# GroupNorm attention block, then depthwise convolution, LayerNorm and GELU MLP

A Trainium2 kernel in raw Bass, and a series of changes to it. Each change is traced through the code, then its result is given.

The kernel normalises two images by groups, runs eight-head attention on each, adds the residual, and then applies a second group norm, a 7x7 depthwise convolution, a layer norm and a GELU MLP. Queries and keys are split into three bf16 parts in `part` and stacked into `qs` and `ks` by SP DMAs, some of them through `parts_dram`. For each of the 16 heads TensorE computes scores into `sm`, VectorE takes row maxima, GpSimd splits them into bf16 parts, ScalarE exponentiates the scores in `st`, and TensorE accumulates into `pv`. `maxima_plan` spreads the score tiles over the heads, ahead of the exponentials that need them. Every engine runs its own instruction stream, and counting semaphores are the only order between them.

## The inputs

The reference program's inputs, by name, type and shape:

~~~text
x: float32 [2, 128, 32, 32]
L0_conv_Wq: float32 [8, 16, 16]
L0_conv_bq: float32 [8, 16]
L0_conv_Wk: float32 [8, 16, 16]
L0_conv_bk: float32 [8, 16]
L0_conv_Wv: float32 [8, 16, 16]
L0_conv_bv: float32 [8, 16]
L0_conv_Wp: float32 [8, 16, 16]
L0_conv_bp: float32 [8, 16]
L1_conv_conv_w: float32 [128, 1, 7, 7]
L1_conv_conv_b: float32 [128]
L1_conv_ln_g: float32 [128]
L1_conv_ln_b: float32 [128]
L1_conv_w1: float32 [128, 512]
L1_conv_b1: float32 [512]
L1_conv_w2: float32 [512, 128]
L1_conv_b2: float32 [128]
~~~

## The kernel

This version passes the check below. Parts that the changes do not touch are left out, as marked.

~~~python
from contextlib import ExitStack
import concourse.bass as bass
from concourse import mybir
F32 = mybir.dt.float32
BF16 = mybir.dt.bfloat16
ACT = mybir.ActivationFunctionType
ALU = mybir.AluOpType
AX = mybir.AxisListType
P = 128
B = 2
HEADS, D = 8, 16
SIDE = 32
N = SIDE * SIDE
T = B * HEADS
NT = N // P
HALF = N // 2
PARTS = 3
STACK = 6 * D
ROWS = STACK + PARTS
Q_ORDER = (0, 1, 2, 0, 1, 0)
K_ORDER = (0, 0, 0, 1, 1, 2)
SCALE = float(D) ** -0.5
VW = 32
PR = 4
KS = 7
PAD = KS // 2
WIDE = SIDE + 2 * PAD
PADDED = WIDE * WIDE
SHIFTS = 4
CG = P // SHIFTS
GROUPS = P // CG
SPAN = 2
TAPS = GROUPS * KS * SPAN
HID = 4 * P
FC = HID // P
PE_RUNS = (6, 8)
DVE_TAPS = (14, 12)
PE_TAPS = tuple(n // SPAN * KS + n % SPAN * SHIFTS for n in PE_RUNS)
PE_ROWS = tuple(-(-n // SPAN) for n in PE_RUNS)
ALONE = 8
POOL_TAPS = tuple(KS * KS - PE_TAPS[b] - DVE_TAPS[b] for b in range(B))
PIECES = ((0, 0, N), (1, 0, HALF), (1, HALF, N))
TOP = SIDE // 2 + PAD
GN_EPS = 1e-5
LN_EPS = 1e-6
(C_GROUP, C_WQ, C_WK) = range(0, 3 * P, P)
(V_BQ, V_BK, V_BP, V_CB, V_G, V_B, V_B2, V_B1) = range(3 * P, 3 * P + 8)
C_SOON = V_B1 + FC
(C_WV, C_WP, C_ID, C_CENTRE, C_MEAN, C_ONES, C_MASK) = range(C_SOON, C_SOON + 7 * P, P)
C_TAPS = C_MASK + CG
C_CONV = C_TAPS + TAPS
C_END = C_CONV + KS * KS
FINISH = HEADS + 1
OT_AT = 128
LAG = 3
def maxima_plan():
    tiles = [(s, i) for s in range(T) for i in range(NT)]
    first = [tiles.pop(0) for _ in range(2 * NT - LAG)]
    counts = [[1] * NT for _ in range(T)]
    counts[FINISH] = [1] * LAG + [0, 0, 1, 2, 1]
    for t in range(FINISH + 1, FINISH + 5):
        counts[t][NT - 1] = 2
    return first, [[[tiles.pop(0) for _ in range(n) if tiles] for n in head] for head in counts]
def turned(t):
    return LAG + 3 if t == FINISH + 1 else LAG + 2
def build(nc, x, wpack, bvrow, ones3, w1, w2, out):
    parts_dram = nc.dram_tensor("parts_dram", (2, B, PARTS, HEADS, D, N), BF16, kind="Internal").ap()
    pad_dram = nc.dram_tensor("pad_dram", (B, P, PADDED + SHIFTS), F32, kind="Internal").ap()
    first_tiles, plan = maxima_plan()
    with ExitStack() as ctx:
        def sb(name, shape, dt=F32):
            return ctx.enter_context(nc.sbuf_tensor(name, shape, dt))
        def sem(name):
            return ctx.enter_context(nc.semaphore(name))
# ... lines 75 to 77 left out
        bv = sb("bv", [1, P])
        rest = sb("rest", [P, 2, N])
        part = sb("part", [P, 2, PARTS, N], BF16)
        qs = sb("qs", [P, T * N], BF16)
        ks = sb("ks", [P, T * N], BF16)
# ... lines 83 to 86 left out
        mlast = sb("mlast", [P, 2, NT])
        mparts = sb("mparts", [P, 2, PARTS * NT], BF16)
        mrows = sb("mrows", [PARTS * NT, 2, P], BF16)
        idb = sb("idb", [P, P], BF16)
        u = sb("u", [P, 2, 2 * P])
# ... lines 92 to 111 left out
        ps = ctx.enter_context(nc.psum_tensor("ps", [P, 8, HALF], F32))
# ... lines 113 to 137 left out
        def var_out(k):
            return sm[0][:, 0:quarter(k)] if k == 0 else pv[:, P * k:P * k + quarter(k)]
        def scale_out(k):
            return sm[1] if k == 0 else mi
        def quarter(k):
            return (PIECES[k][2] - PIECES[k][1]) // 4
        def tiles(k):
            return (PIECES[k][2] - PIECES[k][1]) // P
        def var_turned(k):
            return sm[0][:, HALF:HALF + NT] if k == 0 else pv[:, 3 * P + NT * k:3 * P + NT * k + tiles(k)]
# ... lines 148 to 151 left out
        def vec(c, n=1):
            return w[:, c:c + n]
        def image(tile):
            return tile.rearrange("p (a c) -> p a c", c=SIDE)
        def window(k, tap):
            _, lo, hi = PIECES[k]
            dy, dx = tap // KS, tap % KS
            return xpad[:, 0:PADDED].rearrange("p (a c) -> p a c", c=WIDE)[
                :, lo // SIDE + dy:hi // SIDE + dy, dx:dx + SIDE]
        def weight(tap):
            return w[:, C_CONV + tap:C_CONV + tap + 1]
        made = {}
        def S(name, b=None):
            full = name if b is None else f"{name}_{b}"
            if full not in made:
                made[full] = sem(full)
            return made[full]
# ... lines 169 to 182 left out
        def later(t, n):
            return not isinstance(t, int) or t >= n
        def gn_stats(v, n, source, arrived):
            stats, chan, _, _, _, _, _ = gn_tiles[n]
            for c in range(2):
                v.wait_ge(*arrived(c))
                nc.vector.bn_stats(stats[:, 6 * c:6 * c + 6],
                                   source[:, c * HALF:(c + 1) * HALF]).then_inc(S("gn_stats"), 1)
            v.wait_ge(S("gn_stats"), 2 * n + 2)
            nc.vector.bn_aggr(chan[:, :], stats[:, :]).then_inc(S("gn_chan"), 1)
# ... lines 193 to 202 left out
        def gn_vareps(v, n):
            v.wait_ge(S("gn_var"), n + 1)
            nc.vector.tensor_scalar(gn_tiles[n][4][:, :], mi[:, 2 * n + 1:2 * n + 2], GN_EPS, None, ALU.add)\
                .then_inc(S("gn_ve"), 1)
        def gn_apply(v, n, source, dest, done):
            rs, mean = gn_tiles[n][5:7]
            v.wait_ge(S("gn_rstd"), n + 1)
            if len(dest.shape) == 2:
                nc.vector.tensor_scalar(dest, source, mean[:, 0:1], rs[:, 0:1],
                                        ALU.subtract, ALU.mult).then_inc(done, 1)
            else:
                for c in range(2):
                    rows = slice(c * SIDE // 2, (c + 1) * SIDE // 2)
                    nc.vector.tensor_scalar(dest[:, rows, :], image(source)[:, rows, :], mean[:, 0:1], rs[:, 0:1],
                                            ALU.subtract, ALU.mult).then_inc(done, 1)
        def gn_pe_mean(t, n):
            t.wait_ge(S("gn_chan"), n + 1)
            nc.tensor.matmul(mi[:, 2 * n:2 * n + 1], group, gn_tiles[n][1][:, 0:1], start=True, stop=True)\
                .then_inc(S("gn_mean"), 1)
        def gn_pe_var(t, n):
            t.wait_ge(S("gn_spread"), n + 1)
            nc.tensor.matmul(mi[:, 2 * n + 1:2 * n + 2], group, gn_tiles[n][3][:, :], start=True, stop=True)\
                .then_inc(S("gn_var"), 1)
        def gn_pool(g, n):
            ve, rs = gn_tiles[n][4:6]
            g.wait_ge(S("gn_ve"), n + 1)
            nc.gpsimd.tensor_tensor(rs[:, :], ve[:, :], power[:, 0:1], ALU.pow).then_inc(S("gn_rstd"), 1)
        @block.sync
        def _(sp):
            def send_parts(b, n):
                for i in range(2):
                    sp.wait_ge(S(f"part{i}{n}", b), 1)
                    sp.dma_start(parts_dram[i, b, n].rearrange("h d n -> (h d) n"),
                                 part[:, i, n, :]).then_inc(S(f"sent{i}{n}", b), 16)
            def stack_head(b, n):
                for i, (order, dst) in enumerate(((Q_ORDER, qs), (K_ORDER, ks))):
                    sp.wait_ge(S(f"part{i}{n}", b), 1)
                    for g in range(STACK // D):
                        if order[g] == n:
                            sp.dma_start(dst[g * D:(g + 1) * D, 0:N], part[0:D, i, n, :])\
                                .then_inc(S("stack_head", n), 16)
            def fetch_stack(b, n, lo, hi, done):
                for i, (order, dst) in enumerate(((Q_ORDER, qs), (K_ORDER, ks))):
                    sp.wait_ge(S(f"sent{i}{n}", b), 16)
                    for g in range(STACK // D):
                        if order[g] == n:
                            sp.dma_start(
                                dst[g * D:(g + 1) * D, (b * HEADS + lo) * N:(b * HEADS + hi) * N]
                                .rearrange("d (h n) -> d h n", n=N),
                                parts_dram[i, b, n, lo:hi].rearrange("h d n -> d h n")).then_inc(done, 16)
            sp.dma_start(xs[:, 0, :], x[0]).then_inc(S("x", 0), 16)
            sp.dma_start(w[:, 0:C_SOON], wpack[:, 0:C_SOON]).then_inc(S("w_soon"), 16)
            sp.dma_start(xs[:, 1, :], x[1]).then_inc(S("x", 1), 16)
            sp.dma_start(w[:, C_SOON:C_END], wpack[:, C_SOON:C_END]).then_inc(S("w"), 16)
            sp.dma_start(bv[:, :], bvrow).then_inc(S("bv"), 16)
            sp.dma_start(ks[STACK:ROWS, :], ones3).then_inc(S("kones"), 16)
            for n in range(PARTS):
                stack_head(0, n)
                send_parts(0, n)
            for n in range(PARTS):
                fetch_stack(0, n, 1, 2, S("stack_second"))
            for n in range(PARTS):
                fetch_stack(0, n, 2, HEADS, S("stack", 0))
            sp.dma_start(w1s[:, :], w1).then_inc(S("w12"), 16)
            sp.dma_start(w2s[:, :, :], w2.rearrange("(f p) c -> p f c", p=P)).then_inc(S("w12"), 16)
            def row_max(s, r):
                sp.wait_ge(mt_done, s + 1)
                sp.dma_start(qs[STACK:ROWS, bass.ds(s * N, N)].rearrange("r (i p) -> r i p", p=P),
                             mrows[:, r, :]).then_inc(s_mrow[r], 16)
            def replicate(b):
                ends = (0, TOP * WIDE, (SIDE + PE_ROWS[b] - 1) * WIDE)
                for h in range(2):
                    lo, hi = ends[h], ends[h + 1]
                    sp.wait_ge(S("xpad", b), h + 1)
                    sp.dma_start(pad_dram[b, :, lo + h * (SHIFTS - 1):hi + SHIFTS - 1],
                                 xpad[:, lo + h * (SHIFTS - 1):hi + SHIFTS - 1]).then_inc(S(f"pad_sent{h}", b), 16)
                for h in range(2):
                    lo, hi = ends[h], ends[h + 1]
                    sp.wait_ge(S(f"pad_sent{h}", b), 16)
                    if b:
                        sp.wait_ge(S("conv0", b - 1), 1)
                        sp.wait_ge(S("conv1", b - 1), 1)
                    for s in range(SHIFTS):
                        sp.dma_start(xr[s * CG:(s + 1) * CG, :, lo:hi],
                                     pad_dram[b, :, lo + s:hi + s].rearrange("(g c) n -> c g n", c=CG))\
                            .then_inc(S(f"rep{h}", b), 16)
            send_parts(1, 0)
            for s in range(3):
                row_max(s, s % 2)
            send_parts(1, 1)
            row_max(3, 1)
            row_max(4, 0)
            send_parts(1, 2)
            for n in range(PARTS):
                fetch_stack(1, n, 0, HEADS, S("stack", 1))
            row_max(5, 1)
            with sp.Fori(3, T // 2 - 1) as pair:
                row_max(2 * pair, 0)
                row_max(2 * pair + 1, 1)
            replicate(0)
            for s in range(T - 2, T):
                row_max(s, s % 2)
            replicate(1)
            for k, (b, lo, hi) in enumerate(PIECES):
# ... lines 307 to 310 left out
        def _(g):
# ... lines 312 to 327 left out
            def split_max(s, r):
                if later(s, 2):
                    g.wait_ge(mt_ready, s - 1)
                g.wait_ge(max_done, NT * s + NT)
                hi, mid, lo = (mparts[:, r, n * NT:(n + 1) * NT] for n in range(PARTS))
                nc.gpsimd.tensor_tensor(hi, zeros[:, :], mx[:, r, :], ALU.subtract).then_inc(m_step, 1)
                g.wait_ge(m_step, 5 * s + 1)
# ... lines 335 to 362 left out
            def add_products(h, lo, hi):
                for k in range(max(lo, 1), min(hi, POOL_TAPS[1])):
                    m = (POOL_TAPS[1] - 1) * h + k - 1
                    g.wait_ge(S("act_product", 1), POOL_TAPS[1] * h + k + 1)
                    if m:
                        g.wait_ge(S("pool_tap", 1), m)
                    half = acc_pool[:, h * HALF:(h + 1) * HALF]
                    nc.gpsimd.tensor_tensor(half, half, product[:, m % 2 * HALF:(m % 2 + 1) * HALF], ALU.add)\
                        .then_inc(S("pool_tap", 1), 1)
            def ln_pow(k):
                g.wait_ge(S("ln_ve"), k + 1)
                nc.gpsimd.tensor_tensor(rstd[:, k, 0:tiles(k)], vareps[:, k, 0:tiles(k)], power[:, 0:tiles(k)],
                                        ALU.pow).then_inc(S("ln_rstd"), 1)
            with g.Fori(1, (FINISH + 1) // 2 + 1) as pair:
                split_max(2 * pair, 0)
                split_max(2 * pair + 1, 1)
            gn_pool(g, B)
            split_max(FINISH + 3, 0)
            conv_taps(0, 2)
            for s in range(FINISH + 4, T):
                split_max(s, s % 2)
                conv_taps(3 * (s - FINISH - 4) + 2, 3 * (s - FINISH - 4) + 5)
            conv_taps(3 * (T - FINISH - 4) + 2, POOL_TAPS[0])
            ln_pow(0)
            gn_pool(g, B + 1)
# ... lines 388 to 393 left out
        def _(a):
# ... lines 395 to 398 left out
            def values(b):
                a.wait_ge(S("projv", b), 1)
                for c in range(2):
                    for j in range(4):
                        last = nc.scalar.activation(
                            va[:, :].rearrange("p (t j v) -> p j t v", j=NT, v=VW)
                            [:, 4 * c + j, b * HEADS:(b + 1) * HEADS, 0:D],
                            st[c][:, j * P:(j + 1) * P].rearrange("p (h d) -> p h d", d=D), ACT.Copy)
                last.then_inc(S("va", b), 1)
            for i in range(2):
                a.wait_ge(S(f"proj{i}", 0), 1)
                nc.scalar.activation(part[:, i, 0, :], sm[i], ACT.Identity, bias=vec(V_BQ + i)).then_inc(S(f"part{i}0", 0), 1)
            values(0)
            for i in range(2):
                a.wait_ge(S(f"proj{i}", 1), 1)
                a.wait_ge(S("stack_head", 0), 16 * 6)
                a.wait_ge(S(f"sent{i}0", 0), 16)
                nc.scalar.activation(part[:, i, 0, :], projected[1][i], ACT.Identity, bias=vec(V_BQ + i))\
                    .then_inc(S(f"part{i}0", 1), 1)
                a.wait_ge(S(f"part{i}2", 0), 1)
                nc.scalar.activation(rest[:, i, :], projected[1][i], ACT.Identity, bias=vec(V_BQ + i))\
                    .then_inc(S(f"copied{i}"), 1)
            values(1)
            def copy_max(s, r):
                a.wait_ge(mt_ready, s + 1)
                if later(s, 2):
                    a.wait_ge(s_mrow[r], (s - r) * 8)
                nc.scalar.activation(mrows[:, r, :], mt, ACT.Copy).then_inc(mt_done, 1)
            def copy_u(t, r):
                a.wait_ge(pv_done, NT * t + NT)
                if later(t, 2):
                    a.wait_ge(ot_ready, t - 1)
                nc.scalar.activation(u[:, r, :], pv[:, 0:2 * P], ACT.Copy).then_inc(u_ready, 1)
            def head(t, r, turn=LAG + 2, also={}):
                for j in range(NT):
                    for c in range(2):
                        a.wait_ge(st_ready, 2 * NT * t + (2 * j + c + 1))
                        if c == 0 and not (isinstance(t, int) and NT * t + j < PR):
                            a.wait_ge(pv_done, NT * t + (j - PR + 1))
                        nc.scalar.activation(pr[:, j % PR, c * HALF:(c + 1) * HALF], st[c], ACT.Exp,
                                             scale=SCALE).then_inc(exp_done, 1)
                    if j == 0 and later(t, 1):
                        copy_u(t - 1, 1 - r)
                    if j == turn:
                        copy_max(t + 1, 1 - r)
                    if j in also:
                        also[j]()
            def copy_oc():
                a.wait_ge(S("ot_T", 0), 1)
                nc.scalar.activation(oc[:, 0, :], sm[0], ACT.Copy).then_inc(S("oc", 0), 1)
            copy_max(0, 0)
            head(0, 0)
            head(1, 1)
            with a.Fori(1, FINISH // 2) as pair:
                head(2 * pair, 0)
                head(2 * pair + 1, 1)
            for t in range(FINISH - 1, T - 2):
                head(t, t % 2, turned(t), also={LAG: copy_oc} if t == FINISH else {})
            def ln_square(k):
                b, lo, hi = PIECES[k]
                a.wait_ge(S("centred"), k + 1)
                nc.scalar.activation(sq[b][:, lo:hi], centred[:, lo:hi], ACT.Square).then_inc(S("sq"), 1)
                nc.scalar.activation(yc[b][:, lo:hi], centred[:, lo:hi], ACT.Copy).then_inc(S("yc"), 1)
            def gelus(k, first=0, end=FC):
                b, lo, hi = PIECES[k]
                for f in range(first, end):
                    a.wait_ge(S("hid"), FC * k + f + 1)
                    a.wait_ge(S("b1"), 1)
                    nc.scalar.activation(hid[b][:, f, lo:hi], sm[f % 2][:, lo:hi], ACT.Gelu,
                                         bias=b1s[:, f:f + 1]).then_inc(S("gelu"), 1)
            def first_products(lo, hi):
                for m in range(lo, min(hi, POOL_TAPS[0] - ALONE)):
                    tap = PE_TAPS[0] + DVE_TAPS[0] + ALONE + m
                    a.wait_ge(S("xpad", 0), 2)
                    a.wait_ge(S("pool_tap", 0), ALONE + max(m - 1, 0))
                    nc.scalar.activation(image(products[m % 2]), window(0, tap), ACT.Copy, scale=weight(tap))\
                        .then_inc(S("act_product", 0), 1)
            def half_products(h, lo, hi):
                for k in range(lo, min(hi, POOL_TAPS[1])):
# ... lines 478 to 487 left out
                    nc.scalar.activation(image(dest), window(1 + h, tap), ACT.Copy, scale=weight(tap))\
                        .then_inc(S("act_product", 1), 1)
            head(T - 2, 0, also={j: lambda m=j - 1: first_products(m, m + 1) for j in range(1, NT)})
            head(T - 1, 1, None, also={3: lambda: ln_square(0)})
            copy_u(T - 1, 1)
            a.wait_ge(S("ot_T", 1), 1)
            nc.scalar.activation(oc[:, 1, 0:HALF], lower[:, 0:HALF], ACT.Copy).then_inc(S("oc", 1), 1)
            gelus(0)
            half_products(0, 0, POOL_TAPS[1])
# ... lines 497 to 504 left out
        def _(v):
            def split_rest(i):
                v.wait_ge(S(f"proj{i}", 0), 1)
                v.wait_ge(S(f"part{i}0", 0), 1)
                nc.vector.scalar_tensor_tensor(out=rest[:, i, :], in0=sm[i], scalar=vec(V_BQ + i),
                                               in1=part[:, i, 0, :], op0=ALU.add, op1=ALU.subtract)\
                    .then_inc(S(f"rest{i}", 0), 1)
            def split_copied(i):
                v.wait_ge(S(f"copied{i}"), 1)
                v.wait_ge(S(f"part{i}0", 1), 1)
                nc.vector.tensor_tensor(rest[:, i, :], rest[:, i, :], part[:, i, 0, :], ALU.subtract)\
                    .then_inc(S(f"rest{i}", 1), 1)
            def split_mid(b, i):
                v.wait_ge(S(f"rest{i}", b), 1)
                if b:
                    v.wait_ge(S(f"sent{i}1", b - 1), 16)
                nc.vector.tensor_copy(part[:, i, 1, :], rest[:, i, :]).then_inc(S(f"part{i}1", b), 1)
            def split_low(b, i):
                v.wait_ge(S(f"part{i}1", b), 1)
                if b:
                    v.wait_ge(S(f"sent{i}2", b - 1), 16)
                nc.vector.tensor_tensor(part[:, i, 2, :], rest[:, i, :], part[:, i, 1, :], ALU.subtract)\
                    .then_inc(S(f"part{i}2", b), 1)
            gn_stats(v, 0, xs[:, 0, :], lambda c: (S("x", 0), 16))
            gn_spread(v, 0)
            gn_vareps(v, 0)
            gn_apply(v, 0, xs[:, 0, :], xn[:, 0, :], S("xn", 0))
            gn_stats(v, 1, xs[:, 1, :], lambda c: (S("x", 1), 16))
            gn_spread(v, 1)
            v.wait_ge(S("w_soon"), 16)
            split_rest(0)
            gn_vareps(v, 1)
            split_rest(1)
            for i in range(2):
                split_mid(0, i)
            gn_apply(v, 1, xs[:, 1, :], xn[:, 1, :], S("xn", 1))
            for i in range(2):
                split_low(0, i)
            def maxima(s, r, i):
                v.wait_ge(s_ready, NT * s + (i + 1))
                if i == 0 and later(s, 2):
                    v.wait_ge(m_step, 5 * s - 5)
                nc.vector.tensor_reduce(mx[:, r, i:i + 1], sm[i % 2], AX.X, ALU.max).then_inc(max_done, 1)
            def normalise(t, r):
                v.wait_ge(ot_ready, t + 1)
                nc.vector.reciprocal(rden[:, r, :, :], otp[:, :, :, D]).then_inc(rd_ready, 1)
                v.wait_ge(rd_ready, t + 1)
                nc.vector.tensor_tensor(
                    ot[:, :, bass.ds(t * D, D)].rearrange("p (q k) d -> p q k d", k=2),
                    otp[:, :, :, 0:D],
                    rden[:, r, :, :].rearrange("p q (k a) -> p q k a", a=1).broadcast_to([P, 4, 2, D]), ALU.mult).then_inc(ot_done, 1)
            def head(t, r, also={}):
                for i in range(NT):
                    if isinstance(t, int):
                        for s, n in plan[t][i]:
                            maxima(s, s % 2, n)
                    elif i < LAG:
                        maxima(t + 1, 1 - r, NT - LAG + i)
                    else:
                        maxima(t + 2, r, i - LAG)
                    if i == 3 and later(t, 1):
                        normalise(t - 1, 1 - r)
                    if i in also:
                        also[i]()
            def residual():
                v.wait_ge(S("projp", 0), 1)
                nc.vector.scalar_tensor_tensor(out=x1[:, 0, :], in0=sm[1], scalar=vec(V_BP), in1=xs[:, 0, :],
                                               op0=ALU.add, op1=ALU.add).then_inc(S("x1", 0), 1)
            inner = xpad[:, 0:PADDED].rearrange("p (a c) -> p a c", c=WIDE)[:, PAD:PAD + SIDE, PAD:PAD + SIDE]
            def conv_taps(k, lo, hi=None):
# ... lines 575 to 577 left out
                for n in range(lo, DVE_TAPS[b] if hi is None else min(hi, DVE_TAPS[b])):
                    tap = PE_TAPS[b] + n
                    if n == 0:
                        v.wait_ge(S("xpad", b), 2)
                        if b == 0:
                            v.wait_ge(st_ready, 2 * NT * (HEADS + 1))
                        nc.vector.tensor_scalar(sums, window(k, tap), weight(tap), vec(V_CB), ALU.mult, ALU.add)\
                            .then_inc(S("dve_tap", b), 1)
# ... lines 586 to 600 left out
            def ln_copy(k):
                v.wait_ge(S("ln_var"), k + 1)
                nc.vector.tensor_copy(variance[:, k, 0:quarter(k)], var_out(k)).then_inc(S("ln_row"), 1)
            def ln_eps(k):
                v.wait_ge(S("ln_turned"), k + 1)
                nc.vector.tensor_scalar(vareps[:, k, 0:tiles(k)], var_turned(k), LN_EPS, None, ALU.add)\
                    .then_inc(S("ln_ve"), 1)
# ... lines 608 to 616 left out
            def ln_apply(k):
                b, lo, hi = PIECES[k]
                v.wait_ge(S("scale"), k + 1)
                v.wait_ge(S("yc"), k + 1)
                nc.vector.tensor_tensor(yn[:, b, lo:hi], yc[b][:, lo:hi], scale_out(k)[:, 0:hi - lo], ALU.mult)\
                    .then_inc(S("yn"), 1)
            def output(k):
                b, lo, hi = PIECES[k]
                v.wait_ge(S("mlp"), k + 1)
                nc.vector.scalar_tensor_tensor(out=fin[b][:, lo:hi], in0=mlp_out[:, lo:hi], scalar=vec(V_B2),
                                               in1=x1[:, b, lo:hi], op0=ALU.add, op1=ALU.add).then_inc(S("fin"), 1)
            for s, i in first_tiles:
                maxima(s, s, i)
            def split_more(i):
                split_copied(i)
                split_mid(1, i)
            head(0, 0, {4: lambda: split_more(0)})
            head(1, 1, {4: lambda: split_more(1)})
            head(2, 0, {4: lambda: split_low(1, 0)})
            head(3, 1, {4: lambda: split_low(1, 1)})
            with v.Fori(2, FINISH // 2) as pair:
                head(2 * pair, 0)
                head(2 * pair + 1, 1)
            def apply_mid():
                v.wait_ge(S("xpad0"), 1)
                gn_apply(v, B, x1[:, 0, :], inner, S("xpad", 0))
            also = {FINISH: {LAG + 1: residual},
                    FINISH + 1: {4: lambda: gn_stats(v, B, x1[:, 0, :], lambda c: (S("x1", 0), 1))},
                    FINISH + 2: {0: lambda: gn_spread(v, B), 2: lambda: gn_vareps(v, B), 4: apply_mid}}
            for t in range(FINISH - 1, T - 2):
                head(t, t % 2, also.get(t, {}))
            v.wait_ge(S("w12"), 32)
            nc.vector.tensor_scalar(w1g[:, :], w1s[:, :], vec(V_G), None, ALU.mult).then_inc(S("w1g"), 1)
# ... lines 650 to 664 left out
            for c in range(2):
                v.wait_ge(S("projp", 1), c + 1)
                cols = slice(c * HALF, (c + 1) * HALF)
                nc.vector.scalar_tensor_tensor(out=x1[:, 1, cols], in0=lower[:, cols], scalar=vec(V_BP),
                                               in1=xs[:, 1, cols], op0=ALU.add, op1=ALU.add).then_inc(S("x1", 1), 1)
            gn_stats(v, B + 1, x1[:, 1, :], lambda c: (S("x1", 1), c + 1))
            gn_spread(v, B + 1)
            gn_vareps(v, B + 1)
# ... lines 673 to 696 left out
        def _(t_):
            def project(b, i):
                t_.wait_ge(S("xn", b), 1)
                if b:
                    t_.wait_ge(S("va", 0), 1)
                    t_.wait_ge(S("gn_ve"), B)
                for c in range(2):
                    last = nc.tensor.matmul(projected[b][i][:, c * HALF:(c + 1) * HALF], vec(C_WQ + i * P, P),
                                            xn[:, b, c * HALF:(c + 1) * HALF], start=True, stop=True)
                last.then_inc(S(f"proj{i}", b), 1)
            def project_v(b, lo, hi):
                t_.wait_ge(S("bv"), 16)
                t_.wait_ge(S("w"), 16)
                if b:
                    t_.wait_ge(S("copied0"), 1)
                for j in range(lo, hi):
                    o = st[j // 4][:, (j % 4) * P:(j % 4 + 1) * P]
                    nc.tensor.matmul(o, xn[:, b, j * P:(j + 1) * P], vec(C_WV, P), start=True, stop=False)
                    last = nc.tensor.matmul(o, ones[0:1, :], bv[:, :], start=False, stop=True)
                if hi == NT:
                    last.then_inc(S("projv", b), 1)
            def keep_busy(n):
                for _ in range(n):
                    nc.tensor.matmul(pv, warm[:, 0:P], warm[:, :], start=True, stop=True)
            t_.wait_ge(S("warm"), 1)
            keep_busy(10)
            t_.wait_ge(S("w_soon"), 16)
            gn_pe_mean(t_, 0)
            keep_busy(2)
            gn_pe_var(t_, 0)
            keep_busy(5)
            project(0, 0)
            gn_pe_mean(t_, 1)
            project(0, 1)
            gn_pe_var(t_, 1)
            project_v(0, 0, NT)
            project(1, 0)
            project(1, 1)
            project_v(1, 0, 4)
            def scores(s, i):
                if NT * s + i >= 2:
                    t_.wait_ge(max_done, NT * s + (i - 1))
                if (s, i) == (FINISH + 2, 0):
                    t_.wait_ge(S("oc", 0), 1)
                if (s, i) == (FINISH + 2, 1):
                    t_.wait_ge(S("x1", 0), 1)
                for c in range(2):
                    last = nc.tensor.matmul(sm[i % 2][:, c * HALF:(c + 1) * HALF],
                                            qs[0:STACK, bass.ds(s * N + i * P, P)],
                                            ks[0:STACK, bass.ds(s * N + c * HALF, HALF)], start=True, stop=True)
                last.then_inc(s_ready, 1)
            def turn_max(s, r):
                t_.wait_ge(m_step, 5 * s + 5)
                if later(s, 1):
                    t_.wait_ge(mt_done, s)
                if later(s, 2):
                    t_.wait_ge(ot_done, s - 1)
                nc.tensor.transpose(mt, mparts[:, r, :], idb[:, :]).then_inc(mt_ready, 1)
            def turn_u(t, r):
                t_.wait_ge(u_ready, t + 1)
                t_.wait_ge(mt_done, min(t + 2, T))
                if t == FINISH + 1:
                    t_.wait_ge(S("gn_ve"), B + 1)
                if later(t, 1):
# ... lines 761 to 765 left out
            def scores_t(t, j):
                for c in range(2):
                    if not (isinstance(t, int) and 2 * NT * t + 2 * j + c < 2):
                        t_.wait_ge(exp_done, 2 * NT * t + (2 * j + c - 1))
                    nc.tensor.matmul(st[c], ks[0:ROWS, bass.ds(t * N + j * P, P)],
                                     qs[0:ROWS, bass.ds(t * N + c * HALF, HALF)],
                                     start=True, stop=True).then_inc(st_ready, 1)
            def times_v(t, r, j):
# ... lines 774 to 781 left out
                last.then_inc(pv_done, 1)
            def head(t, r, turn=LAG + 2, also=()):
                for j in range(NT):
                    if j == 0:
                        t_.wait_ge(s_mrow[r], (t - r) * 8 + 16)
                    scores_t(t, j)
                    if j:
                        times_v(t, r, j - 1)
                    elif t:
                        times_v(t - 1, 1 - r, NT - 1)
                    if j == turn:
                        turn_max(t + 1, 1 - r)
                    if j == 3 and t:
                        turn_u(t - 1, 1 - r)
                    for step, function, *given in also:
                        if step == j:
                            function(*given)
                    for s, i in plan[t][j]:
                        scores(s, i)
            def finish_turn():
                t_.wait_ge(ot_done, HEADS)
                t_.wait_ge(max_done, NT * (FINISH + 2) - 1)
                for i in range(NT):
                    last = nc.tensor.transpose(sm[0][:, i * P:(i + 1) * P], ot[:, i, 0:P], ident)
                last.then_inc(S("ot_T", 0), 1)
            def finish_project():
                t_.wait_ge(S("oc", 0), 1)
                t_.wait_ge(max_done, NT * (FINISH + 2))
                for c in range(2):
                    last = nc.tensor.matmul(sm[1][:, c * HALF:(c + 1) * HALF], vec(C_WP, P),
                                            oc[:, 0, c * HALF:(c + 1) * HALF], start=True, stop=True)
                last.then_inc(S("projp", 0), 1)
            def mid_mean():
                t_.wait_ge(mt_done, FINISH + 3)
                t_.wait_ge(ot_done, FINISH + 1)
                gn_pe_mean(t_, B)
            for i in range(2):
                t_.wait_ge(S(f"rest{i}", 0), 1)
                t_.wait_ge(S(f"part{i}0", 0), 1)
            for n in range(PARTS):
                t_.wait_ge(S("stack_head", n), 32 * (PARTS - n))
            t_.wait_ge(S("idb"), 1)
            for s, i in first_tiles:
                if (s, i) == (1, 0):
                    t_.wait_ge(S("stack_second"), 16 * 12)
                scores(s, i)
                if s == 0 and 1 <= i <= 4:
                    project_v(1, i + 3, i + 4)
                if (s, i) == (1, 2):
                    t_.wait_ge(S("copied1"), 1)
                    turn_max(0, 0)
            t_.wait_ge(S("kones"), 16)
            t_.wait_ge(S("va", 1), 1)
            also = {FINISH: [(LAG, finish_turn), (LAG + 2, finish_project)],
                    FINISH + 2: [(0, mid_mean), (2, gn_pe_var, t_, B)]}
            for t in range(T - 2):
                if t == 0:
                    t_.wait_ge(S("stack", 0), 16 * 12)
                if t == HEADS - 3:
                    t_.wait_ge(S("stack", 1), 16 * 12)
                head(t, t % 2, turned(t), also.get(t, ()))
            def conv(b, half, lo, hi):
                if lo == 0:
                    t_.wait_ge(S(f"rep{half}", b), 16 * SHIFTS)
                for m in range(lo, hi):
                    dy, e = m // SPAN, m % SPAN
                    at = (dy + half * SIDE // 2) * WIDE + e * SHIFTS
                    for g in range(GROUPS):
                        rows = xr[:, g, at:at + SIDE // 2 * WIDE].rearrange("p (a c) -> p a c", c=WIDE)
                        last = nc.tensor.matmul(conv_out[g * CG:(g + 1) * CG, half * HALF:(half + 1) * HALF],
                                                wt[:, g * KS * SPAN + m, :], rows[:, :, 0:SIDE],
                                                start=(m == 0), stop=(m == PE_RUNS[b] - 1))
                if hi == PE_RUNS[b]:
                    last.then_inc(S(f"conv{half}", b), 1)
            def first_bias():
                t_.wait_ge(S("w12"), 32)
                t_.wait_ge(S("wt"), 1)
                t_.wait_ge(max_done, NT * T)
                for f in range(FC):
                    last = nc.tensor.matmul(sm[1][:, f:f + 1], w1s[:, f * P:(f + 1) * P], vec(V_B), start=True, stop=True)
                last.then_inc(S("lnb"), 1)
            def banks(k):
                _, lo, hi = PIECES[k]
                return [slice(c, c + HALF) for c in range(lo, hi, HALF)]
            def centre_out(k):
                b = PIECES[k][0]
                t_.wait_ge(S("y"), k + 1)
                t_.wait_ge(S("b1"), 1)
                for cols in banks(k):
                    last = nc.tensor.matmul(centred[:, cols], centre, y[b][:, cols], start=True, stop=True)
                last.then_inc(S("centred"), 1)
# ... lines 873 to 882 left out
            def ln_turn(k):
                t_.wait_ge(S("ln_row"), k + 1)
                for n in range(quarter(k) // P):
                    last = nc.tensor.matmul(var_turned(k).rearrange("p (q n) -> p q n", n=quarter(k) // P)[:, :, n],
                                            variance[:, k, n * P:(n + 1) * P], ident[:, 0:P:VW],
                                            start=True, stop=True)
                last.then_inc(S("ln_turned"), 1)
            def ln_scale(k):
                t_.wait_ge(S("diag"), k + 1)
                t_.wait_ge(*((S("yn"), 2) if k == 2 else (S("yc"), k + 1)))
                for c in range(len(banks(k))):
                    last = nc.tensor.matmul(scale_out(k)[:, c * HALF:(c + 1) * HALF], ones,
                                            diag[:, c * HALF:(c + 1) * HALF], start=True, stop=True)
                last.then_inc(S("scale"), 1)
            def mlp(k, f, c=None):
                b = PIECES[k][0]
                if f == 0:
                    t_.wait_ge(S("yn"), k + 1)
                    t_.wait_ge(S("w1g"), 1)
                elif f >= 2:
                    t_.wait_ge(S("gelu"), FC * k + f - 1)
                for n, cols in enumerate(banks(k)):
                    if c is None or c == n:
                        last = nc.tensor.matmul(sm[f % 2][:, cols], w1g[:, f * P:(f + 1) * P],
                                                yn[:, b, cols], start=True, stop=True)
                if c != 0:
                    last.then_inc(S("hid"), 1)
            def mlp_down(k, f):
                b = PIECES[k][0]
                t_.wait_ge(S("gelu"), FC * k + f + 1)
                if f == 0:
                    if k:
                        t_.wait_ge(S("fin"), 1)
                    else:
                        t_.wait_ge(S("x1", 1), 2)
                for cols in banks(k):
                    last = nc.tensor.matmul(mlp_out[:, cols], w2s[:, f, :], hid[b][:, f, cols],
                                            start=(f == 0), stop=(f == FC - 1), skip_group_check=True)
                if f == FC - 1:
                    last.then_inc(S("mlp"), 1)
            units = PE_RUNS[0]
            head(T - 2, 0, also=[(0, first_bias)]
                 + [(1 + n * 7 // (2 * units), conv, 0, n // units, n % units, n % units + 1) for n in range(2 * units)])
            head(T - 1, 1, None,
                 also=[(2, centre_out, 0), (3, ln_var, 0), (4, ln_turn, 0), (7, ln_scale, 0)])
            times_v(T - 1, 1, NT - 1)
            turn_u(T - 1, 1)
            mlp(0, 0, 0)
            t_.wait_ge(ot_done, T)
            for i in range(NT):
                last = nc.tensor.transpose(lower[:, i * P:(i + 1) * P], ot[:, i, P:2 * P], ident)
                if i % (NT // 2) == NT // 2 - 1:
                    last.then_inc(S("ot_T", 1), 1)
            mlp(0, 0, 1)
            for c, done in enumerate((S("oc", 1), S("oc_low"))):
                t_.wait_ge(done, 1)
                nc.tensor.matmul(lower[:, c * HALF:(c + 1) * HALF], vec(C_WP, P), oc[:, 1, c * HALF:(c + 1) * HALF],
                                 start=True, stop=True).then_inc(S("projp", 1), 1)
            mlp(0, 1)
            mlp(0, 2, 0)
            gn_pe_mean(t_, B + 1)
            mlp(0, 2, 1)
            gn_pe_var(t_, B + 1)
            mlp(0, 3)
            for f in range(FC):
                mlp_down(0, f)
            units = PE_RUNS[1]
            conv(1, 0, 0, units)
            conv(1, 1, 0, 1)
            centre_out(1)
            conv(1, 1, 1, 3)
            ln_var(1)
            conv(1, 1, 3, 4)
            ln_turn(1)
            conv(1, 1, 4, 7)
            ln_scale(1)
            conv(1, 1, 7, units)
            mlp(1, 0)
            mlp(1, 1)
            centre_out(2)
            mlp(1, 2)
            ln_var(2)
            mlp(1, 3)
            ln_turn(2)
            for f in range(0, FC - 1):
                mlp_down(1, f)
            ln_scale(2)
            for f in range(FC - 1, FC):
                mlp_down(1, f)
            mlp(2, 0)
            mlp(2, 1)
            for f in range(2, FC):
                mlp(2, f)
                mlp_down(2, f - 2)
            for f in range(2, FC):
                mlp_down(2, f)
    return nc
def kernel(**inputs):
# ... lines 981 to 983 left out
    def get(name):
        return np.ascontiguousarray(inputs[name])
    def heads_on_diagonal(m):
        full = np.zeros((P, P), m.dtype)
        for h in range(HEADS):
            full[h * D:(h + 1) * D, h * D:(h + 1) * D] = m[h].T
        return full
# ... lines 991 to 994 left out
    mask = np.tile(np.eye(CG, dtype=f32), (SHIFTS, 1))
# ... lines 996 to 1017 left out
    args = [nc.dram_tensor(n, a.shape, mybir.dt.from_np(a.dtype), kind="ExternalInput").ap()
            for n, a in arrays.items()]
    out = nc.dram_tensor("out", (B, P, N), F32, kind="ExternalOutput").ap()
# ... lines 1021 to 1024 left out
~~~

## The check

Each version is built for the chip and then run in the instruction-level simulator with its race detector on. The run must end, and the outputs must be finite and agree with the reference within bounds. A version can fail by a data race (a PSUM bank conflict among them), a semaphore race, a deadlock, NaN or inf, wrong values, a read of memory that it has not written, or a refusal by the build. The simulator fills memory that was never written with NaN and refuses most reads of bytes that still belong to an earlier tile.

## Change 1, to the kernel above

~~~diff
--- before.py
+++ after.py
@@ -258,11 +258,11 @@
             sp.dma_start(ks[STACK:ROWS, :], ones3).then_inc(S("kones"), 16)
             for n in range(PARTS):
                 stack_head(0, n)
+            for n in range(PARTS):
                 send_parts(0, n)
             for n in range(PARTS):
                 fetch_stack(0, n, 1, 2, S("stack_second"))
-            for n in range(PARTS):
-                fetch_stack(0, n, 2, HEADS, S("stack", 0))
+            fetch_stack(0, 0, 2, HEADS, S("stack", 0))
             sp.dma_start(w1s[:, :], w1).then_inc(S("w12"), 16)
             sp.dma_start(w2s[:, :, :], w2.rearrange("(f p) c -> p f c", p=P)).then_inc(S("w12"), 16)
             def row_max(s, r):
@@ -286,9 +286,12 @@
                         sp.dma_start(xr[s * CG:(s + 1) * CG, :, lo:hi],
                                      pad_dram[b, :, lo + s:hi + s].rearrange("(g c) n -> c g n", c=CG))\
                             .then_inc(S(f"rep{h}", b), 16)
+            row_max(0, 0)
+            for n in range(1, PARTS):
+                fetch_stack(0, n, 2, HEADS, S("stack", 0))
             send_parts(1, 0)
-            for s in range(3):
-                row_max(s, s % 2)
+            row_max(1, 1)
+            row_max(2, 0)
             send_parts(1, 1)
             row_max(3, 1)
             row_max(4, 0)
@@ -408,6 +411,9 @@
             for i in range(2):
                 a.wait_ge(S(f"proj{i}", 0), 1)
                 nc.scalar.activation(part[:, i, 0, :], sm[i], ACT.Identity, bias=vec(V_BQ + i)).then_inc(S(f"part{i}0", 0), 1)
+            for i in range(2):
+                a.wait_ge(S(f"rest{i}", 0), 1)
+                nc.scalar.activation(part[:, i, 1, :], rest[:, i, :], ACT.Copy).then_inc(S(f"part{i}1", 0), 1)
             values(0)
             for i in range(2):
                 a.wait_ge(S(f"proj{i}", 1), 1)
@@ -719,12 +725,11 @@
                 for _ in range(n):
                     nc.tensor.matmul(pv, warm[:, 0:P], warm[:, :], start=True, stop=True)
             t_.wait_ge(S("warm"), 1)
-            keep_busy(10)
+            keep_busy(8)
             t_.wait_ge(S("w_soon"), 16)
             gn_pe_mean(t_, 0)
-            keep_busy(2)
             gn_pe_var(t_, 0)
-            keep_busy(5)
+            keep_busy(6)
             project(0, 0)
             gn_pe_mean(t_, 1)
             project(0, 1)
@@ -736,6 +741,10 @@
             def scores(s, i):
                 if NT * s + i >= 2:
                     t_.wait_ge(max_done, NT * s + (i - 1))
+                if (s, i) == (2, 0):
+                    t_.wait_ge(S("stack", 0), 16 * 12)
+                if (s, i) == (HEADS, 0):
+                    t_.wait_ge(S("stack", 1), 16 * 12)
                 if (s, i) == (FINISH + 2, 0):
                     t_.wait_ge(S("oc", 0), 1)
                 if (s, i) == (FINISH + 2, 1):
@@ -825,8 +834,8 @@
                 if (s, i) == (1, 0):
                     t_.wait_ge(S("stack_second"), 16 * 12)
                 scores(s, i)
-                if s == 0 and 1 <= i <= 4:
-                    project_v(1, i + 3, i + 4)
+                if s == 0 and i >= 4:
+                    project_v(1, 2 * i - 8, 2 * i - 6)
                 if (s, i) == (1, 2):
                     t_.wait_ge(S("copied1"), 1)
                     turn_max(0, 0)
@@ -835,10 +844,6 @@
             also = {FINISH: [(LAG, finish_turn), (LAG + 2, finish_project)],
                     FINISH + 2: [(0, mid_mean), (2, gn_pe_var, t_, B)]}
             for t in range(T - 2):
-                if t == 0:
-                    t_.wait_ge(S("stack", 0), 16 * 12)
-                if t == HEADS - 3:
-                    t_.wait_ge(S("stack", 1), 16 * 12)
                 head(t, t % 2, turned(t), also.get(t, ()))
             def conv(b, half, lo, hi):
                 if lo == 0:
@@ -921,7 +926,7 @@
                 if f == FC - 1:
                     last.then_inc(S("mlp"), 1)
             units = PE_RUNS[0]
-            head(T - 2, 0, also=[(0, first_bias)]
+            head(T - 2, 0, also=[(1, first_bias)]
                  + [(1 + n * 7 // (2 * units), conv, 0, n // units, n % units, n % units + 1) for n in range(2 * units)])
             head(T - 1, 1, None,
                  also=[(2, centre_out, 0), (3, ln_var, 0), (4, ln_turn, 0), (7, ln_scale, 0)])
@@ -933,11 +938,11 @@
                 last = nc.tensor.transpose(lower[:, i * P:(i + 1) * P], ot[:, i, P:2 * P], ident)
                 if i % (NT // 2) == NT // 2 - 1:
                     last.then_inc(S("ot_T", 1), 1)
-            mlp(0, 0, 1)
             for c, done in enumerate((S("oc", 1), S("oc_low"))):
                 t_.wait_ge(done, 1)
                 nc.tensor.matmul(lower[:, c * HALF:(c + 1) * HALF], vec(C_WP, P), oc[:, 1, c * HALF:(c + 1) * HALF],
                                  start=True, stop=True).then_inc(S("projp", 1), 1)
+            mlp(0, 0, 1)
             mlp(0, 1)
             mlp(0, 2, 0)
             gn_pe_mean(t_, B + 1)
@@ -946,6 +951,7 @@
             mlp(0, 3)
             for f in range(FC):
                 mlp_down(0, f)
+            keep_busy(6)
             units = PE_RUNS[1]
             conv(1, 0, 0, units)
             conv(1, 1, 0, 1)
~~~

The change regroups the start-up DMAs, delays part of `fetch_stack`, adds ScalarE copies into `part[:, i, 1, :]`, and moves or re-times several TensorE steps and waits. Two things are to be checked: whether every write of `part[:, i, 1, :]` for batch 0 is ordered against its other writers and readers through `S("part{i}1", 0)`, and whether `S("stack", 0)` completes before `scores(2, 0)` without circular waiting.

VectorE still runs `split_mid(0, i)` for both `i` after `split_rest(1)`. With `b` at 0 it waits on `v.wait_ge(S(f"rest{i}", b), 1)` and writes `part[:, i, 1, :]`. ScalarE now has a loop that waits on `a.wait_ge(S(f"rest{i}", 0), 1)` and writes the same `part[:, i, 1, :]`. Both increment `S("part{i}1", 0)`, so it counts to two, while `stack_head`, `send_parts` and `split_low` wait for one.

One increment of `rest{i}` releases both writers, and neither waits on the other. Already for `i` of 0 two engines write the same 1024 columns unordered, and a reader released by the first may run during the second. Both copy the same `rest[:, i, :]`, so if the engines round alike no byte differs; the check judges order, not value.

The fetches for `S("stack", 0)` are 6, 4 and 2 DMAs, 192 in all, which is `16 * 12`. `row_max(0, 0)` in front of the last six needs `turn_max(0, 0)`, which TensorE issues before `scores(2, 0)`. No circle forms there; the two writes of `part` race.

Verdict: it fails with a data race.

Result: the version failed with a data race.

~~~text
RaceCondition: Single-core race (core 0)
WRITE(part) without proper synchronization with prior op WRITE(part) which is Activation instruction #4, but this WRITE is only synchronized with Activation instructions through #3.
Prior Instruction I-504 : ACT Activation wait:S[rest0_0]>=1 out=[dt.bfloat16@part_set+1024:[[6144, 128], [1, 1024]]] in=[dt.float32@rest_set:[[2048, 128], [1, 1024]], 0, 1, 0] func=ActivationFunctionType.Copy  update:S[part01_0]++1
Current Instruction I-1386 : DVE TensorCopy wait:S[rest0_0]>=1 out=[dt.bfloat16@part_set+1024:[[6144, 128], [1, 1024]]] in=[dt.float32@rest_set:[[2048, 128], [1, 1024]]]  update:S[part01_0]++1
~~~

## Change 2, to the kernel above

~~~diff
--- before.py
+++ after.py
@@ -258,11 +258,11 @@
             sp.dma_start(ks[STACK:ROWS, :], ones3).then_inc(S("kones"), 16)
             for n in range(PARTS):
                 stack_head(0, n)
+            for n in range(PARTS):
                 send_parts(0, n)
             for n in range(PARTS):
                 fetch_stack(0, n, 1, 2, S("stack_second"))
-            for n in range(PARTS):
-                fetch_stack(0, n, 2, HEADS, S("stack", 0))
+            fetch_stack(0, 0, 2, HEADS, S("stack", 0))
             sp.dma_start(w1s[:, :], w1).then_inc(S("w12"), 16)
             sp.dma_start(w2s[:, :, :], w2.rearrange("(f p) c -> p f c", p=P)).then_inc(S("w12"), 16)
             def row_max(s, r):
@@ -286,9 +286,12 @@
                         sp.dma_start(xr[s * CG:(s + 1) * CG, :, lo:hi],
                                      pad_dram[b, :, lo + s:hi + s].rearrange("(g c) n -> c g n", c=CG))\
                             .then_inc(S(f"rep{h}", b), 16)
+            row_max(0, 0)
+            for n in range(1, PARTS):
+                fetch_stack(0, n, 2, HEADS, S("stack", 0))
             send_parts(1, 0)
-            for s in range(3):
-                row_max(s, s % 2)
+            row_max(1, 1)
+            row_max(2, 0)
             send_parts(1, 1)
             row_max(3, 1)
             row_max(4, 0)
@@ -408,6 +411,9 @@
             for i in range(2):
                 a.wait_ge(S(f"proj{i}", 0), 1)
                 nc.scalar.activation(part[:, i, 0, :], sm[i], ACT.Identity, bias=vec(V_BQ + i)).then_inc(S(f"part{i}0", 0), 1)
+            for i in range(2):
+                a.wait_ge(S(f"rest{i}", 0), 1)
+                nc.scalar.activation(part[:, i, 1, :], rest[:, i, :], ACT.Copy).then_inc(S(f"part{i}1", 0), 1)
             values(0)
             for i in range(2):
                 a.wait_ge(S(f"proj{i}", 1), 1)
@@ -535,8 +541,6 @@
             split_rest(0)
             gn_vareps(v, 1)
             split_rest(1)
-            for i in range(2):
-                split_mid(0, i)
             gn_apply(v, 1, xs[:, 1, :], xn[:, 1, :], S("xn", 1))
             for i in range(2):
                 split_low(0, i)
@@ -630,8 +634,8 @@
             def split_more(i):
                 split_copied(i)
                 split_mid(1, i)
-            head(0, 0, {4: lambda: split_more(0)})
-            head(1, 1, {4: lambda: split_more(1)})
+            head(0, 0, {7: lambda: split_more(0)})
+            head(1, 1, {7: lambda: split_more(1)})
             head(2, 0, {4: lambda: split_low(1, 0)})
             head(3, 1, {4: lambda: split_low(1, 1)})
             with v.Fori(2, FINISH // 2) as pair:
@@ -732,10 +736,13 @@
             project_v(0, 0, NT)
             project(1, 0)
             project(1, 1)
-            project_v(1, 0, 4)
             def scores(s, i):
                 if NT * s + i >= 2:
                     t_.wait_ge(max_done, NT * s + (i - 1))
+                if (s, i) == (2, 0):
+                    t_.wait_ge(S("stack", 0), 16 * 12)
+                if (s, i) == (HEADS, 0):
+                    t_.wait_ge(S("stack", 1), 16 * 12)
                 if (s, i) == (FINISH + 2, 0):
                     t_.wait_ge(S("oc", 0), 1)
                 if (s, i) == (FINISH + 2, 1):
@@ -825,8 +832,8 @@
                 if (s, i) == (1, 0):
                     t_.wait_ge(S("stack_second"), 16 * 12)
                 scores(s, i)
-                if s == 0 and 1 <= i <= 4:
-                    project_v(1, i + 3, i + 4)
+                if s == 0 and i >= 4:
+                    project_v(1, 2 * i - 8, 2 * i - 6)
                 if (s, i) == (1, 2):
                     t_.wait_ge(S("copied1"), 1)
                     turn_max(0, 0)
@@ -835,10 +842,6 @@
             also = {FINISH: [(LAG, finish_turn), (LAG + 2, finish_project)],
                     FINISH + 2: [(0, mid_mean), (2, gn_pe_var, t_, B)]}
             for t in range(T - 2):
-                if t == 0:
-                    t_.wait_ge(S("stack", 0), 16 * 12)
-                if t == HEADS - 3:
-                    t_.wait_ge(S("stack", 1), 16 * 12)
                 head(t, t % 2, turned(t), also.get(t, ()))
             def conv(b, half, lo, hi):
                 if lo == 0:
@@ -938,6 +941,7 @@
                 t_.wait_ge(done, 1)
                 nc.tensor.matmul(lower[:, c * HALF:(c + 1) * HALF], vec(C_WP, P), oc[:, 1, c * HALF:(c + 1) * HALF],
                                  start=True, stop=True).then_inc(S("projp", 1), 1)
+            mlp(0, 0, 1)
             mlp(0, 1)
             mlp(0, 2, 0)
             gn_pe_mean(t_, B + 1)
@@ -946,6 +950,7 @@
             mlp(0, 3)
             for f in range(FC):
                 mlp_down(0, f)
+            keep_busy(6)
             units = PE_RUNS[1]
             conv(1, 0, 0, units)
             conv(1, 1, 0, 1)
~~~

The change moves batch 0's middle split to ScalarE, re-times stack fetches, `split_more` and `project_v`, and adds `mlp(0, 0, 1)` and `keep_busy(6)` calls late on TensorE. Two things are to be checked: whether `part[:, i, 1, :]` is complete before `split_low` and `stack_head` read it, and whether each `S("hid")` count awaited in `gelus` means that the matching `mlp` output in `sm` is finished.

ScalarE waits for `S(f"rest{i}", 0)` and writes `part[:, i, 1, :]`, and `split_mid(0, i)` is gone from VectorE. `S("part{i}1", 0)` then has one producer and one increment. `split_low(0, i)`, `stack_head(0, 1)` and `send_parts(0, 1)` each wait for it, so this place holds.

For piece 0, `gelus` with `f` at 0 waits for `hid` of 1 and reads `sm[0][:, 0:N]`, two PSUM banks. `mlp(0, 0, 0)` signals nothing. The `mlp(0, 0, 1)` in front of the `oc` loop is still there and raises `hid` to 1. A second `mlp(0, 0, 1)` now follows the loop and writes columns 512 to 1023 of `sm[0]` again. Its waits, `S("yn")` and `S("w1g")`, are already met, and with `f` at 0 it awaits no `gelu`.

So ScalarE may be reading that bank while TensorE writes it. The Trainium skill, "PSUM — Partial Sum Buffer", states that two engines on one bank and quadrant at once raise a collision, and that a colliding read mostly gets wrong data. The repeat also lifts `hid` to 2 before `mlp(0, 1)` has run, so `f` of 1 would read `sm[1]` early; `f` of 0 comes first.

Verdict: it fails with a data race.

Result: the version failed with a data race.

~~~text
PsumBankConflict: PSUM bank conflict (core 0): Activation READ(ps) and the earlier PE WRITE(ps) both use PSUM bank 1, partitions 0-31, and nothing orders them: the earlier instruction is PE instruction #1220 and engine Activation is only synchronized with PE instructions through #1217. Two engines may not access one 2048-byte PSUM bank within the same 32-partition quadrant at the same time, reads included and whether or not their bytes overlap (here partitions 0-127 on PE and 0-127 on Activation): the bank is one single-ported RAM per partition and the hardware does not arbitrate. On trn2 the NEFF runs to completion and NRT reports TRAINIUM_NC_ERROR_TYPE_PSUM_COLLISION (NRT_EXEC_COMPLETED_WITH_ERR, code 1004), a colliding read can return corrupted data and a colliding Activation or DVE write is mostly dropped; measured for every pairing of a PE write, an Activation read or write and a DVE read or write in one block, clean across quadrants and across banks. Order the two with a semaphore wait, or put them on different banks. (neuron-cc's scheduler fences such pairs, in a pass concourse does not run; Tile serializes the accesses to each PSUM bank.)
[cut]
~~~

## Change 3, to the kernel above

~~~diff
--- before.py
+++ after.py
@@ -240,7 +240,7 @@
                     for g in range(STACK // D):
                         if order[g] == n:
                             sp.dma_start(dst[g * D:(g + 1) * D, 0:N], part[0:D, i, n, :])\
-                                .then_inc(S("stack_head", n), 16)
+                                .then_inc(S("stack_first"), 16)
             def fetch_stack(b, n, lo, hi, done):
                 for i, (order, dst) in enumerate(((Q_ORDER, qs), (K_ORDER, ks))):
                     sp.wait_ge(S(f"sent{i}{n}", b), 16)
@@ -411,7 +411,7 @@
             values(0)
             for i in range(2):
                 a.wait_ge(S(f"proj{i}", 1), 1)
-                a.wait_ge(S("stack_head", 0), 16 * 6)
+                a.wait_ge(S("stack_first"), 16 * 12)
                 a.wait_ge(S(f"sent{i}0", 0), 16)
                 nc.scalar.activation(part[:, i, 0, :], projected[1][i], ACT.Identity, bias=vec(V_BQ + i))\
                     .then_inc(S(f"part{i}0", 1), 1)
@@ -719,12 +719,11 @@
                 for _ in range(n):
                     nc.tensor.matmul(pv, warm[:, 0:P], warm[:, :], start=True, stop=True)
             t_.wait_ge(S("warm"), 1)
-            keep_busy(10)
+            keep_busy(8)
             t_.wait_ge(S("w_soon"), 16)
             gn_pe_mean(t_, 0)
-            keep_busy(2)
             gn_pe_var(t_, 0)
-            keep_busy(5)
+            keep_busy(6)
             project(0, 0)
             gn_pe_mean(t_, 1)
             project(0, 1)
@@ -818,8 +817,7 @@
             for i in range(2):
                 t_.wait_ge(S(f"rest{i}", 0), 1)
                 t_.wait_ge(S(f"part{i}0", 0), 1)
-            for n in range(PARTS):
-                t_.wait_ge(S("stack_head", n), 32 * (PARTS - n))
+            t_.wait_ge(S("stack_first"), 16 * 12)
             t_.wait_ge(S("idb"), 1)
             for s, i in first_tiles:
                 if (s, i) == (1, 0):
~~~

The change replaces the three `stack_head` semaphores with one, `stack_first`, awaited at its total by ScalarE and TensorE, and shortens the warm-up matmuls. Two things are to be checked: whether `stack_first` can reach `16 * 12` without any step that lies behind a wait on it, and whether `gn_pe_mean` and `gn_pe_var` stay ordered against the reads of `mi` with no `keep_busy` between them.

`stack_head` issues 6, 4 and 2 DMAs for the three parts, each adding 16 to `stack_first`: 192 in all, exactly `16 * 12`. Each waits on its `S(f"part{i}{n}", b)`. Part 0 comes from ScalarE ahead of `values(0)`, parts 1 and 2 from `split_mid(0, i)` and `split_low(0, i)` on VectorE. What VectorE does before `split_low(0, 1)` needs TensorE no further than `gn_pe_var(t_, 1)`, which stands ahead of `project(1, 0)`, the first TensorE step shown to await ScalarE.

ScalarE's wait stands after `values(0)`, so no increment lies behind it, and TensorE's wait lies later still. Since 192 is the whole total, reaching it means all twelve copies have landed. With its `sent{i}0` wait also kept, ScalarE may then overwrite `part[:, i, 0, :]`, and TensorE may read `qs` and `ks`.

`gn_pe_mean` waits for `gn_chan`, `gn_pe_var` for `gn_spread`, and `gn_vareps` for `gn_var`, each at `n + 1`. `keep_busy` has no `wait_ge` and no `then_inc`, and it writes `pv`, not `mi`. Removing it between the two functions removes no ordering edge.

Verdict: it passes the check.

Result: the version passed the check.

## Change 4, to the kernel above

This one passes the check and is taken as given; later changes start from it.

~~~diff
--- before.py
+++ after.py
@@ -258,6 +258,7 @@
             sp.dma_start(ks[STACK:ROWS, :], ones3).then_inc(S("kones"), 16)
             for n in range(PARTS):
                 stack_head(0, n)
+            for n in range(PARTS):
                 send_parts(0, n)
             for n in range(PARTS):
                 fetch_stack(0, n, 1, 2, S("stack_second"))
@@ -408,6 +409,9 @@
             for i in range(2):
                 a.wait_ge(S(f"proj{i}", 0), 1)
                 nc.scalar.activation(part[:, i, 0, :], sm[i], ACT.Identity, bias=vec(V_BQ + i)).then_inc(S(f"part{i}0", 0), 1)
+            for i in range(2):
+                a.wait_ge(S(f"rest{i}", 0), 1)
+                nc.scalar.activation(part[:, i, 1, :], rest[:, i, :], ACT.Copy).then_inc(S(f"part{i}1", 0), 1)
             values(0)
             for i in range(2):
                 a.wait_ge(S(f"proj{i}", 1), 1)
@@ -535,8 +539,6 @@
             split_rest(0)
             gn_vareps(v, 1)
             split_rest(1)
-            for i in range(2):
-                split_mid(0, i)
             gn_apply(v, 1, xs[:, 1, :], xn[:, 1, :], S("xn", 1))
             for i in range(2):
                 split_low(0, i)
@@ -630,8 +632,8 @@
             def split_more(i):
                 split_copied(i)
                 split_mid(1, i)
-            head(0, 0, {4: lambda: split_more(0)})
-            head(1, 1, {4: lambda: split_more(1)})
+            head(0, 0, {7: lambda: split_more(0)})
+            head(1, 1, {7: lambda: split_more(1)})
             head(2, 0, {4: lambda: split_low(1, 0)})
             head(3, 1, {4: lambda: split_low(1, 1)})
             with v.Fori(2, FINISH // 2) as pair:
@@ -732,10 +734,13 @@
             project_v(0, 0, NT)
             project(1, 0)
             project(1, 1)
-            project_v(1, 0, 4)
             def scores(s, i):
                 if NT * s + i >= 2:
                     t_.wait_ge(max_done, NT * s + (i - 1))
+                if (s, i) == (2, 0):
+                    t_.wait_ge(S("stack", 0), 16 * 12)
+                if (s, i) == (HEADS, 0):
+                    t_.wait_ge(S("stack", 1), 16 * 12)
                 if (s, i) == (FINISH + 2, 0):
                     t_.wait_ge(S("oc", 0), 1)
                 if (s, i) == (FINISH + 2, 1):
@@ -825,8 +830,8 @@
                 if (s, i) == (1, 0):
                     t_.wait_ge(S("stack_second"), 16 * 12)
                 scores(s, i)
-                if s == 0 and 1 <= i <= 4:
-                    project_v(1, i + 3, i + 4)
+                if s == 0 and i >= 4:
+                    project_v(1, 2 * i - 8, 2 * i - 6)
                 if (s, i) == (1, 2):
                     t_.wait_ge(S("copied1"), 1)
                     turn_max(0, 0)
@@ -835,10 +840,6 @@
             also = {FINISH: [(LAG, finish_turn), (LAG + 2, finish_project)],
                     FINISH + 2: [(0, mid_mean), (2, gn_pe_var, t_, B)]}
             for t in range(T - 2):
-                if t == 0:
-                    t_.wait_ge(S("stack", 0), 16 * 12)
-                if t == HEADS - 3:
-                    t_.wait_ge(S("stack", 1), 16 * 12)
                 head(t, t % 2, turned(t), also.get(t, ()))
             def conv(b, half, lo, hi):
                 if lo == 0:
@@ -921,7 +922,7 @@
                 if f == FC - 1:
                     last.then_inc(S("mlp"), 1)
             units = PE_RUNS[0]
-            head(T - 2, 0, also=[(0, first_bias)]
+            head(T - 2, 0, also=[(1, first_bias)]
                  + [(1 + n * 7 // (2 * units), conv, 0, n // units, n % units, n % units + 1) for n in range(2 * units)])
             head(T - 1, 1, None,
                  also=[(2, centre_out, 0), (3, ln_var, 0), (4, ln_turn, 0), (7, ln_scale, 0)])
@@ -933,11 +934,11 @@
                 last = nc.tensor.transpose(lower[:, i * P:(i + 1) * P], ot[:, i, P:2 * P], ident)
                 if i % (NT // 2) == NT // 2 - 1:
                     last.then_inc(S("ot_T", 1), 1)
-            mlp(0, 0, 1)
             for c, done in enumerate((S("oc", 1), S("oc_low"))):
                 t_.wait_ge(done, 1)
                 nc.tensor.matmul(lower[:, c * HALF:(c + 1) * HALF], vec(C_WP, P), oc[:, 1, c * HALF:(c + 1) * HALF],
                                  start=True, stop=True).then_inc(S("projp", 1), 1)
+            mlp(0, 0, 1)
             mlp(0, 1)
             mlp(0, 2, 0)
             gn_pe_mean(t_, B + 1)
@@ -946,6 +947,7 @@
             mlp(0, 3)
             for f in range(FC):
                 mlp_down(0, f)
+            keep_busy(6)
             units = PE_RUNS[1]
             conv(1, 0, 0, units)
             conv(1, 1, 0, 1)
~~~

## Change 5, on top of change 4

~~~diff
--- before.py
+++ after.py
@@ -262,8 +262,7 @@
                 send_parts(0, n)
             for n in range(PARTS):
                 fetch_stack(0, n, 1, 2, S("stack_second"))
-            for n in range(PARTS):
-                fetch_stack(0, n, 2, HEADS, S("stack", 0))
+            fetch_stack(0, 0, 2, HEADS, S("stack", 0))
             sp.dma_start(w1s[:, :], w1).then_inc(S("w12"), 16)
             sp.dma_start(w2s[:, :, :], w2.rearrange("(f p) c -> p f c", p=P)).then_inc(S("w12"), 16)
             def row_max(s, r):
@@ -287,9 +286,12 @@
                         sp.dma_start(xr[s * CG:(s + 1) * CG, :, lo:hi],
                                      pad_dram[b, :, lo + s:hi + s].rearrange("(g c) n -> c g n", c=CG))\
                             .then_inc(S(f"rep{h}", b), 16)
+            row_max(0, 0)
+            for n in range(1, PARTS):
+                fetch_stack(0, n, 2, HEADS, S("stack", 0))
             send_parts(1, 0)
-            for s in range(3):
-                row_max(s, s % 2)
+            row_max(1, 1)
+            row_max(2, 0)
             send_parts(1, 1)
             row_max(3, 1)
             row_max(4, 0)
@@ -721,12 +723,11 @@
                 for _ in range(n):
                     nc.tensor.matmul(pv, warm[:, 0:P], warm[:, :], start=True, stop=True)
             t_.wait_ge(S("warm"), 1)
-            keep_busy(10)
+            keep_busy(8)
             t_.wait_ge(S("w_soon"), 16)
             gn_pe_mean(t_, 0)
-            keep_busy(2)
             gn_pe_var(t_, 0)
-            keep_busy(5)
+            keep_busy(6)
             project(0, 0)
             gn_pe_mean(t_, 1)
             project(0, 1)
@@ -734,6 +735,7 @@
             project_v(0, 0, NT)
             project(1, 0)
             project(1, 1)
+            project_v(1, 0, 4)
             def scores(s, i):
                 if NT * s + i >= 2:
                     t_.wait_ge(max_done, NT * s + (i - 1))
~~~

The change issues part of batch 0's `fetch_stack` after `row_max(0, 0)`, shortens the warm-up, and adds `project_v(1, 0, 4)` before the first scores. Two things are to be checked: whether `row_max(0, 0)` and the later fetches can finish without needing anything behind the `S("stack", 0)` wait in `scores(2, 0)`, and whether `st` holds complete batch 1 values when `S("projv", 1)` is signalled.

SP issues `fetch_stack(0, 0, 2, HEADS, ...)`, six DMAs, then `row_max(0, 0)`, then four and two for parts 1 and 2: 12 times 16 is the awaited 192, with no fetch repeated. `row_max(0, 0)` waits for `mt_done` of 1. That comes from `copy_max(0, 0)` behind `values(1)`, fed by `project_v(1, 6, 8)` after tile `(0, 7)` and by `turn_max(0, 0)` after tile `(1, 2)`. `first_tiles` has 13 tiles, so `scores(2, 0)` falls at step 3 of head 0, after both on TensorE. The later fetches wait only for `S(f"sent{i}{n}", b)` of batch 0, sent earlier. Nothing needed lies behind the `S("stack", 0)` wait.

`project_v(1, 0, 4)` fills slices 0 to 3 of `st`; at tiles 4 to 7 the calls cover 0 to 7, so those four are written twice. Each slice restarts with `start=True` and closes with the `bv` term, so the rewrite gives the same sums. Only `hi == NT` signals, once, on the last matmul; matmuls complete in order, so `values(1)` finds all eight slices. The `copied0` wait in `project_v(1, 0, 4)` needs no TensorE step past `project(1, 0)`.

Verdict: it passes the check.

Result: the version passed the check.

## Change 6, on top of change 4

~~~diff
--- before.py
+++ after.py
@@ -57,8 +57,8 @@
     tiles = [(s, i) for s in range(T) for i in range(NT)]
     first = [tiles.pop(0) for _ in range(2 * NT - LAG)]
     counts = [[1] * NT for _ in range(T)]
-    counts[FINISH] = [1] * LAG + [0, 0, 1, 2, 1]
-    for t in range(FINISH + 1, FINISH + 5):
+    counts[FINISH] = [1] * LAG + [0, 0, 1, 1, 1]
+    for t in range(FINISH + 1, FINISH + 6):
         counts[t][NT - 1] = 2
     return first, [[[tiles.pop(0) for _ in range(n) if tiles] for n in head] for head in counts]
 def turned(t):
@@ -258,7 +258,6 @@
             sp.dma_start(ks[STACK:ROWS, :], ones3).then_inc(S("kones"), 16)
             for n in range(PARTS):
                 stack_head(0, n)
-            for n in range(PARTS):
                 send_parts(0, n)
             for n in range(PARTS):
                 fetch_stack(0, n, 1, 2, S("stack_second"))
@@ -287,9 +286,12 @@
                         sp.dma_start(xr[s * CG:(s + 1) * CG, :, lo:hi],
                                      pad_dram[b, :, lo + s:hi + s].rearrange("(g c) n -> c g n", c=CG))\
                             .then_inc(S(f"rep{h}", b), 16)
+            row_max(0, 0)
+            for n in range(1, PARTS):
+                fetch_stack(0, n, 2, HEADS, S("stack", 0))
             send_parts(1, 0)
-            for s in range(3):
-                row_max(s, s % 2)
+            row_max(1, 1)
+            row_max(2, 0)
             send_parts(1, 1)
             row_max(3, 1)
             row_max(4, 0)
~~~

The change shifts score tiles later in `maxima_plan`, interleaves `send_parts` with `stack_head` again, and places `fetch_stack` calls for parts 1 and 2 after `row_max(0, 0)`. Two things are to be checked: whether every planned tile gets its `maxima`, so that `max_done` reaches `NT * T` for `first_bias`, and whether all `fetch_stack` writes to `qs` and `ks` land before the reads that `S("stack", 0)` guards.

`maxima_plan` pops 13 tiles into `first`, 72 for heads 0 to 8, 6 for head 9 and 36 for heads 10 to 13, which makes 127. The last tile goes to step 0 of head 14, where TensorE scores it before `first_bias` at step 1. Head 14 lies far behind the start-up DMAs, where the order is already lost.

The version it starts from keeps its loop `for n in range(PARTS):` around `fetch_stack(0, n, 2, HEADS, S("stack", 0))`: 6, 4 and 2 DMAs, a full 192. After `row_max(0, 0)` the same calls now run again for parts 1 and 2, six more DMAs into the same rows and columns of `qs` and `ks`. They wait only for `S(f"sent{i}{n}", b)` of batch 0, long met, and `row_max(0, 0)` waits for `mt_done`, which awaits no count of `S("stack", 0)`.

So the first repeated `qs` copy of part 1 overwrites an earlier copy with no wait for that copy's completion between them. The Trainium skill, "DMA: Bandwidth & Descriptors", says one queue does not order two DMAs. With 288 possible, 192 at `scores(2, 0)` can also be filled by repeats before every first copy has landed.

Verdict: it fails with a data race.

Result: the version failed with a data race.

~~~text
RaceCondition: Single-core race (core 0)
WRITE(qs) without proper synchronization with prior op WRITE(qs) that updates stack_0 to 112, but this WRITE only waited on stack_0 >= 0. Both are SDMA packets (numbered per (queue, engine) ring, over the whole run, in the order their producers registered them): prior is packets on HWDGE queue of SP (qSPDynamicHW) engines 0,1,2,3,4,5,6,7,8,9,10,11,12,13,14,15 (#42 on engine 0); current is packets on HWDGE queue of SP (qSPDynamicHW) engines 0,1,2,3,4,5,6,7,8,9,10,11,12,13,14,15 (#51 on engine 0): same ring (engine 0), but no packet from #42 up to (not including) #51 carries DMB or WB, and a bit [cut]
[cut]
~~~
